# A change to a kernel

A Trainium2 kernel in raw Bass. Each change is traced through the code before it is run; then its result is given, and at the end why.

## The inputs

From the reference program:

~~~python
kernel_name = 'mk_seq_preln_d4_jaxref_r8_49b393'
~~~

The reference program's inputs, by name, type and shape:

~~~text
L0_attn_x: float32 [2, 512, 256]
L0_attn_Wq: float32 [256, 2048]
L0_attn_bq: float32 [2048]
L0_attn_Wk: float32 [256, 2048]
L0_attn_bk: float32 [2048]
L0_attn_Wv: float32 [256, 2048]
L0_attn_bv: float32 [2048]
L0_attn_Wo: float32 [2048, 256]
L0_attn_bo: float32 [256]
L0_ffn_router: float32 [256, 8]
L0_ffn_w_up_gate: float32 [8, 256, 352]
L0_ffn_w_down: float32 [8, 176, 256]
L0_ffn_shared_w_up_gate: float32 [256, 1408]
L0_ffn_shared_w_down: float32 [704, 256]
L1_attn_ln1_w: float32 [256]
L1_attn_ln1_b: float32 [256]
L1_attn_ln2_w: float32 [256]
L1_attn_ln2_b: float32 [256]
L1_attn_time_decay: float32 [256]
L1_attn_time_first: float32 [256]
L1_attn_tmk: float32 [256]
L1_attn_tmv: float32 [256]
L1_attn_tmr: float32 [256]
L1_attn_Wk: float32 [256, 256]
L1_attn_Wv: float32 [256, 256]
L1_attn_Wr: float32 [256, 256]
L1_attn_Wo: float32 [256, 256]
L1_attn_cmk: float32 [256]
L1_attn_cmr: float32 [256]
L1_attn_Wck: float32 [1024, 256]
L1_attn_Wcv: float32 [256, 1024]
L1_attn_Wcr: float32 [256, 256]
L1_ffn_wg: float32 [256, 8]
L1_ffn_fc1_w: float32 [8, 256, 1024]
L1_ffn_fc1_b: float32 [8, 1024]
L1_ffn_fc2_w: float32 [8, 1024, 256]
L1_ffn_fc2_b: float32 [8, 256]
L2_attn_norm_w: float32 [256]
L2_attn_in_proj_w: float32 [1024, 256]
L2_attn_conv_w: float32 [512, 1, 4]
L2_attn_conv_b: float32 [512]
L2_attn_x_proj_w: float32 [33, 512]
L2_attn_dt_w: float32 [512, 1]
L2_attn_dt_b: float32 [512]
L2_attn_A_log: float32 [512, 16]
L2_attn_D_param: float32 [512]
L2_attn_out_proj_w: float32 [256, 512]
L2_ffn_w_gate_up: float32 [2048, 256]
L2_ffn_w_proj: float32 [256, 1024]
L3_attn_wq: float32 [256, 256]
L3_attn_wk: float32 [256, 64]
L3_attn_wv: float32 [256, 64]
L3_attn_wo: float32 [256, 256]
L3_ffn_Wr: float32 [16, 256]
L3_ffn_bias: float32 [16]
L3_ffn_Wg: float32 [16, 256, 128]
L3_ffn_Wu: float32 [16, 256, 128]
L3_ffn_Wd: float32 [16, 128, 256]
L3_ffn_sWg: float32 [256, 128]
L3_ffn_sWu: float32 [256, 128]
L3_ffn_sWd: float32 [128, 256]
~~~

## The kernel

This version passes the check below. Parts that the changes do not touch are left out, as marked.

~~~python
from contextlib import ExitStack
import concourse.bass as bass
from concourse import mybir
import numpy as np
F32 = mybir.dt.float32
F32R = mybir.dt.float32r
BF16 = mybir.dt.bfloat16
U32 = mybir.dt.uint32
ALU = mybir.AluOpType
ACT = mybir.ActivationFunctionType
AX = mybir.AxisListType
P = 128
BATCH, SEQ, DM = 2, 512, 256
TOK = BATCH * SEQ
TT = TOK // P
KT = DM // P
ST = SEQ // P
# ... lines 18 to 30 left out
    def step(self, ins):
        ins.then_inc(self.sem, 1)
        self.n = self.n + 1
    def sync(self):
        self.eng.wait_ge(self.sem, self.n)
def build(nc, t, out):
    ctx = ExitStack()
    with ctx:
        def sb(name, shape, dt=F32):
            return fixed.take(name, shape, dt)
        def sem(name):
            return ctx.enter_context(nc.semaphore(name))
        psum = ctx.enter_context(nc.psum_tensor("psum", [P, 8, 512], F32))
        bank = [psum[:, i, :] for i in range(8)]
# ... lines 45 to 47 left out
            def take(self, name, shape, dt=F32):
                here = self.at
                self.at += (int(np.prod(shape[1:])) * mybir.dt.size(dt) + 31) // 32 * 32
                assert self.at <= self.end, (name, self.at - self.start)
                return nc.alloc_sbuf_tensor_at(name, shape, dt, offset=here)
# ... lines 53 to 72 left out
        before = sb("before", [P, P], BF16)
# ... lines 74 to 98 left out
        w, we = work.fresh(), w_even.fresh()
# ... lines 100 to 132 left out
        s_res = sem("residual_added")
# ... lines 134 to 145 left out
        WB = 3
# ... lines 147 to 161 left out
        s_cleared = sem("slot_rows_cleared_or_m2_c_rows_or_f3_share_rows_stored")
# ... lines 163 to 190 left out
        ffn0.name, ffn0.routed, ffn0.bank, ffn0.count_bank = "f0", 8, 3, 2
# ... lines 192 to 240 left out
        def col_b(name, k):
            return cols_b[:, ROWS_B[name][0] + k:ROWS_B[name][0] + k + 1]
        decay = sb("decay", [P, KT])
        s_rows_b = sem("rows_b_or_f1_fc2_b_loaded")
        we, w = w_even.fresh(), work.fresh()
# ... lines 246 to 302 left out
        CAP1 = 2 * TOK // EXPERTS1
        CT = CAP1 // P
        ex = Layer()
        ex.name, ex.routed, ex.bank, ex.count_bank = "f1", EXPERTS1, 7, 7
# ... lines 307 to 339 left out
        CT2 = CH2 // P
        STATE, TAPS = 16, 4
        w6 = w_odd.fresh()
        we, w = w_even.fresh(), work.fresh()
        in_raw = we.take("m2_in_raw", [P, 2 * CT2, DM])
        out_raw = we.take("m2_out_raw", [P, KT, CH2])
        xp_raw = we.take("m2_x_raw", [2 * STATE + 1, CH2])
# ... lines 347 to 361 stand in the diff
        u2 = w.take("m2_u", [P, CT2, TOK])
        dt2 = w.take("m2_dt", [P, 2, TOK])
        du2 = w.take("m2_dtu", [P, 2, TOK])
        sz2 = w.take("m2_silu_z", [P, 2, TOK])
        xi2 = [w.take(f"m2_in{i}", [P, BATCH, TAPS - 1 + SEQ]) for i in range(2)]
        A2 = w.take("m2_A", [P, 2 * STATE + 1, 2])
        A_exp = w.take("m2_A_exp", [P, CT2, STATE])
# ... lines 369 to 371 left out
        tmp2 = [w.take(f"m2_tmp{i}", [P, 2, TOK]) for i in range(3)]
# ... lines 373 to 380 left out
        for c in range(2):
            turns2.append((outT[:, 2 * c:2 * c + 2, :], [out_raw[:, k, (2 * c + m) * P:(2 * c + m + 1) * P]
                                                         for m in range(2) for k in range(KT)]))
        s_xpT = sem("m2_x_weights_ready")
        s_aexp = sem("m2_A_exp_ready")
        s_in_mm = sem("m2_in_product")
        s_in = sem("m2_in_ready")
        s_conv = sem("m2_conv_ready")
        s_u = sem("m2_u_ready")
        s_ssm_mm = sem("m2_x_product")
        s_bc = sem("m2_bc_steps")
        s_sp_arg = sem("m2_softplus_argument")
        s_sp_fn = sem("m2_softplus_function")
        s_dt = sem("m2_dt_ready")
        s_du, DU_0 = s_h0, 2 * ffn0.routed
        s_du_mm, DU_MM_0 = s_slots_mm, ffn0.routed + EXPERTS1
        s_duT, DUT_0 = s_slots, ffn0.routed + EXPERTS1
        s_B_mm = sem("m2_b_input_turned_back")
        s_cw = [sem(f"m2_c_spread{v}") for v in range(2)]
# ... lines 400 to 405 stand in the diff
        s_z_mm = sem("m2_z_product")
        s_sz = sem("m2_silu_z_ready")
        s_y5 = sem("m2_y_ready")
        s_o5_mm = sem("m2_out_product")
# ... lines 410 to 412 left out
        x_hi = w.take("f2_x_hi", [P, KT, TOK], F32R)
        x_lo = w.take("f2_x_lo", [P, KT, TOK], F32R)
# ... lines 415 to 419 left out
        sumsq = w.take("f2_sum_of_squares", [P, TOK])
# ... lines 421 to 455 left out
        we = w_even.fresh()
# ... lines 457 to 527 left out
        ffn3.name, ffn3.routed, ffn3.bank = "f3", EXPERTS3, 3
# ... lines 529 to 547 left out
        def _(sp):
# ... lines 549 to 628 left out
            sp.wait_ge(s_res, ADDED["f0"])
# ... lines 630 to 648 left out
            sp.wait_ge(s_res, ADDED["m1"])
            load_ternary(0)
            sp.dma_start(fc2_b[:], t["L1_ffn_fc2_b"].rearrange("(a e) d -> a e d", a=1).broadcast_to([P, EXPERTS1, DM])).then_inc(s_rows_b, 16)
# ... lines 652 to 658 left out
            for e in range(EXPERTS1):
# ... lines 660 to 669 left out
                elif e == 3:
                    load_ternary(2)
                elif e == 6:
                    sp.dma_start(in_raw[:], rows("L2_attn_in_proj_w")).then_inc(s_w1, 16)
                    sp.dma_start(out_raw[:], rows("L2_attn_out_proj_w")).then_inc(s_w1, 16)
# ... lines 675 to 682 stand in the diff
                    sp.wait_ge(s_hc, 2 * N - 2)
                n = N % STATE
                sp.dma_start(c_wide[N % 2][:], c_rows[n:n + 1, :].broadcast_to([P, TOK])).then_inc(s_cw[N % 2], 16)
            sp.wait_ge(s_wt, len(turns1) + len(turns2) + len(turns6))
# ... lines 687 to 713 left out
            for n in range(UNITS3):
                if n == 0:
                    sp.wait_ge(s_low3, 2)
                elif n == 1:
                    sp.wait_ge(s_low3, 4)
                elif n == 2:
# ... lines 720 to 727 left out
            sp.dma_start(share_rows, shareT[:]).then_inc(s_cleared, 16)
            sp.wait_ge(s_cleared, 64)
# ... lines 730 to 736 left out
            for c in range(4):
                sp.wait_ge(s_res, ADDED["f3"] - 3 + c)
# ... lines 739 to 741 left out
        def _(pool):
# ... lines 743 to 773 left out
            def put_tokens(g, n):
                pool.wait_ge(s_cleared, 32)
# ... lines 776 to 790 left out
            def sum_squares():
                pool.wait_ge(s_o5_mm, 4)
# ... lines 793 to 805 left out
            def spread_and_states():
                pool.wait_ge(s_norm, TT * 8)
                pool.tensor_tensor(x[:], x[:], xn[:], ALU.add).then_inc(s_sum, 1)
                def state(N, v, i):
                    for c in range(2):
                        pool.wait_ge(s_scan, 2 * N + c + 1)
                        if c == 0:
                            pool.wait_ge(s_cw[v], 16 * i + 16)
                        if not early(N, 1):
                            pool.wait_ge(s_y_mm, 2 * N + c - 1)
                        pool.tensor_tensor(hc2[c][:], h2[c][:], c_wide[v][:].rearrange("p (b s) -> p b s", b=BATCH), ALU.mult
# ... lines 817 to 822 stand in the diff
                for u in range(STACKS3):
                    ch.step(pool.memset(k_stack3[u][:].bitcast(F32), 0.0))
                    ch.step(pool.memset(q_stack3[u][:].bitcast(F32), 0.0))
                ch.sync()
                for c in range(2):
                    for u in range(STACKS3):
                        rows = k_stack3[u][96:128]
                        ins = pool.affine_select(rows, rows.bitcast(F32), pattern=[[-1, REP3], [0, SEQ]], base=-REP3 * c,
                                                 channel_multiplier=1, compare_op=ALU.not_equal, fill=-1.0)
                        if c == 0:
                            ch.step(ins)
                        else:
                            ins.then_inc(s_clear3, 1)
                    ch.sync()
                pool.wait_ge(s_clear3, STACKS3)
            def clear_v():
                pool.wait_ge(s_res, ADDED["f2"])
# ... lines 840 to 872 left out
        def _(pe):
# ... lines 874 to 990 left out
            def open_sums(c):
                pe.matmul(bank[c], ones_bf[0:1, :], zero_row[:], start=True, stop=True)
# ... lines 993 to 1120 left out
            def token_major(wT, src, banks, k_n, done):
                for j in range(TT):
                    for k in range(k_n):
                        mm = pe.matmul(bank[banks + j // 2][:, (j % 2) * DM:(j % 2 + 1) * DM], src[:, k, j * P:(j + 1) * P],
                                       wT[:, k, :], start=(k == 0), stop=(k == k_n - 1))
                    if j % 2:
                        mm.then_inc(done, 1)
# ... lines 1128 to 1221 left out
            def state_space2():
                pe.wait_ge(s_res, ADDED["f1"])
                pe.wait_ge(s_w1, LOADED["m2"])
                turn_weights(turns2)
                for c in range(CT2):
                    mm = pe.transpose(bank[7][:, c * 64:c * 64 + 33], xp_raw[:, c * P:(c + 1) * P], ident[0:33, 0:33])
                mm.then_inc(s_cols_mm, 1)
                pe.wait_ge(s_wt, len(turns1) + len(turns2))
                busy_until_normalised(7, 6, s_norm, 6 * TT, 2)
# ... lines 1231 to 1237 stand in the diff
                            mm = pe.matmul(bank[banks + b], inT[:, k, m * P:(m + 1) * P], xnT[:, k, b * SEQ:(b + 1) * SEQ],
                                           start=(k == 0), stop=(k == KT - 1))
# ... lines 1240 to 1259 stand in the diff
                        mm = pe.transpose(bank[4 + 2 * c + j // 4][:, j % 4 * P:(j % 4 + 1) * P], du2[:, c, j * P:(j + 1) * P], ident[:])
                    mm.then_inc(s_du_mm, 1)
                def turn_back(half, n, c):
                    N = STATE * half + n
                    if n:
                        pe.wait_ge(s_scan, 2 * N + c - 1)
# ... lines 1266 to 1272 stand in the diff
                    mm.then_inc(s_B_mm, 1)
                def add_state(half, n, c):
                    pe.wait_ge(s_hc, 2 * (STATE * half + n) + c + 1)
                    for b in range(BATCH):
                        mm = pe.matmul(bank[2 * c + b], ident[:], hc2[c][:, b, :], start=False, stop=True,
# ... lines 1278 to 1294 stand in the diff
                        if n:
                            add_state(half, n - 1, 1)
                        if n + 1 < STATE:
                            turn_back(half, n + 1, 1)
# ... lines 1299 to 1312 stand in the diff
                busy_until_normalised(8, 6)
                ln_turn(8, xn)
                pe.wait_ge(s_xlo, 8)
                for c in range(4):
                    open_sums(c)
# ... lines 1318 to 1328 left out
                def down(n):
                    b, m = n // MT, n % MT
                    for part, ready in ((h_hi, s_hhi), (h_lo, s_hlo)):
                        pe.wait_ge(ready, n + 1)
                        for j in range(ST):
                            mm = pe.matmul(bank[2 * b + j // 2][:, (j % 2) * DM:(j % 2 + 1) * DM], part[n % 2][:, j * P:(j + 1) * P],
                                           prT[:, m, :], start=False, stop=True, skip_group_check=True)
# ... lines 1336 to 1345 left out
            def attention3():
                busy_until_normalised(9, 6, s_res, ADDED["f2"] - 4)
                ln_turn(9, xn)
                pe.wait_ge(s_w1, LOADED["a3"])
                def project(n, wT, rows, b, bank_):
                    if n < 4:
                        pe.wait_ge(s_xT0, 9 + b)
                        pe.wait_ge(s_xT1, 9 + b)
                    else:
                        pe.wait_ge(s_low3, n - 3)
                    for k in range(KT):
                        mm = pe.matmul(bank[bank_][0:rows], wT[k], xnT[:, k, b * SEQ:(b + 1) * SEQ], start=(k == 0), stop=(k == KT - 1))
                    mm.then_inc(s_qk3_mm, 1)
                wq = [[wq3[:, k, c * P:(c + 1) * P] for k in range(KT)] for c in range(KT)]
                wk = [wk3[:, k, :] for k in range(KT)]
                project(0, wq[0], P, 0, 4)
# ... lines 1362 to 1393 left out
                def turned_scores(n, i):
# ... lines 1395 to 1403 left out
                    for h, j in enumerate(heads):
                        pe.matmul(o[:, h], k_stack3[u][:, j, s0:s0 + P], q_stack3[u][:, s0:], start=(h == 0), stop=False,
                                  skip_group_check=True)
                    pe.matmul(o[:, :, 0:P], ident_bf[:], maskT_bf[:].unsqueeze(1).broadcast_to([P, len(heads), P]),
                              start=False, stop=True, skip_group_check=True).then_inc(s_scT3, 1)
                def attend(n, s):
# ... lines 1410 to 1416 left out
                    for j in range(REP3):
# ... lines 1418 to 1420 left out
                        mm = pe.matmul(bank[6][32 * j:32 * j + 32, s * P:], v_all3[:, b * ST + s, g, :],
                                       probT3[n % 2][:, at:at + wide], start=(s == 0), stop=(s == ST - 1), tile_position=(0, 32 * j),
                                       skip_group_check=True)
                    if s == ST - 1:
                        mm.then_inc(s_pv3, 1)
                def turn_back(n):
                    pe.wait_ge(s_pvT3, n + 1)
                    if n + 2 < UNITS3:
                        pe.wait_ge(s_mrow3, n + 3)
                    if n >= 1:
                        pe.wait_ge(s_o3, n)
                    for j in range(ST):
                        mm = pe.transpose(bank[7][:, j * P:(j + 1) * P], pvT3[:, j * P:(j + 1) * P], ident[:])
                    mm.then_inc(s_back3, 1)
# ... lines 1435 to 1521 left out
        def _(act):
# ... lines 1523 to 1561 left out
            def experts0():
# ... lines 1563 to 1568 left out
                def silu(e):
# ... lines 1570 to 1572 left out
                    act.activation(gate0[e % 2][:, 0, :], bank[4][:, 0:CAP0], ACT.Silu).then_inc(s_gelu, 1)
                    act.wait_ge(s_fc1_mm, 3 * e + 3)
                    act.activation(gate0[e % 2][0:TAIL0, 1, :], bank[6][64:64 + TAIL0, 0:CAP0], ACT.Silu).then_inc(s_gelu, 1)
# ... lines 1576 to 1581 left out
                act.activation(g.small[1][:], g.small[0][:], ACT.Exp).then_inc(g.s_exp, 1)
# ... lines 1583 to 1599 left out
            def copy_turned(jobs):
                for dst, blocks in jobs:
# ... lines 1602 to 1604 left out
                    act.copy(dst, src.rearrange("p (a c) -> p a c", a=dst.shape[1]) if len(dst.shape) == 3 else src).then_inc(s_wt, 1)
            def shifted(m, wname, bname):
                for b in range(BATCH):
                    act.wait_ge(s_turn, KT * BATCH * m + KT * b + 1)
                    act.activation(xp[:, 0, b, 1:], bank[2 * b], ACT.Identity, scale=col_b(wname, 0),
                                   bias=col_b(bname, 0)).then_inc(s_xp[0], 1)
            def recurrence1():
                copy_turned(turns1)
                act.wait_ge(s_cols, 2)
                act.activation(decay[:], cols_b[:, ROWS_B["L1_attn_time_decay"][0]:][:, 0:KT], ACT.Exp).then_inc(s_decay, 1)
                shifted(2, "L1_attn_ln1_w", "L1_attn_ln1_b")
                def exponents(m):
                    for c in range(4):
                        act.wait_ge(s_arg, 4 * m + c + 1)
                        act.activation(tm[c][:], tm[c][:], ACT.Exp).then_inc(s_ex, 1)
                for n, dst in enumerate((kk, vv, sr)):
                    if n == 2:
                        exponents(0)
                    for m in range(KT):
                        act.wait_ge(s_kvr_mm, 4 * n + 2 * m + 2)
                        o = dst[:, m].rearrange("p (b s) -> p b s", b=BATCH)
                        src = psum[:, 4 * (n % 2) + 2 * m:4 * (n % 2) + 2 * m + 2, :]
                        if n < 2:
                            act.copy(o, src).then_inc(s_kvr, 1)
# ... lines 1629 to 1640 left out
            def experts1():
                ln_copy(4)
                act.wait_ge(ex.s_diff, ex.turn)
                act.activation(ex.small[1][:], ex.small[0][:], ACT.Exp).then_inc(ex.s_exp, 1)
                def copy_slots(e):
                    act.wait_ge(s_slots_mm, SLOTS_1 + e + 1)
                    act.copy(slots[e % 2][:], bank[4].rearrange("p (k c) -> p k c", k=KT)).then_inc(s_slots, 1)
                def gelu(e):
                    if e >= 2:
                        act.wait_ge(s_eo_mm, SLOTS_1 + e - 1)
                    for c in range(4):
                        act.wait_ge(s_fc1_mm, FC1_1 + 4 * e + c + 1)
                        for m in range(2):
                            at = FC1B + MT * e + 2 * c + m
                            ins = act.activation(hid1[e % 2][:, 2 * c + m, :], bank[5 + c % 2][:, m * CAP1:(m + 1) * CAP1], ACT.Gelu,
                                                 bias=cols_a[:, at:at + 1])
                        ins.then_inc(s_gelu, 1)
# ... lines 1658 to 1662 left out
            def state_space2():
                copy_turned(turns2)
                act.wait_ge(s_w1, LOADED["m2"])
                act.activation(A_exp[:], A_raw[:], ACT.Exp).then_inc(s_aexp, 1)
# ... lines 1667 to 1678 stand in the diff
                def decay_of(half, n, c):
                    N = STATE * half + n
                    if n:
                        act.wait_ge(s_scan, 2 * N + c - 1)
                    else:
                        act.wait_ge(s_dt, 2 * half + c + 1)
                    act.activation(dec2[c][:].rearrange("p b s -> p (b s)"), dt2[:, c], ACT.Exp,
                                   scale=A2[:, N, c:c + 1]).then_inc(s_dec, 1)
# ... lines 1687 to 1693 stand in the diff
                        ins = act.mul(duB[:, n % 2, j, :], duT[:, j, :], bc_cols[:, j, n:n + 1])
                    ins.then_inc(s_duB, 1)
                def copy_input(half, c):
                    act.wait_ge(s_du_mm, DU_MM_0 + 2 * half + c + 1)
# ... lines 1698 to 1723 stand in the diff
                            decay_of(half, n, 0)
                        if n + 1 < STATE:
                            scale_input(half, n + 1, 1)
                        if n:
# ... lines 1728 to 1734 stand in the diff
                    act.wait_ge(s_qk3_mm, n + 1)
                    act.activation(dst[0], bank[bank_][0:dst[0].shape[0]], ACT.Copy, scale=scale).then_inc(s_high3, 1)
                def exponent(n, i):
                    t_, heads = JOBS3[i]
# ... lines 1739 to 1742 left out
                    act.activation(probT3[n % 2][:, PROB3[i]:PROB3[i] + wide], bank[TURNED3[at % 3]][:, 0:wide], ACT.Exp
                                   ).then_inc(s_exp3, 1)
                for n in range(UNITS3 + 2):
                    if 2 <= n:
# ... lines 1747 to 1749 left out
                        act.copy(pvT3[:], bank[6]).then_inc(s_pvT3, 1)
# ... lines 1751 to 1753 left out
                for c in range(4):
                    act.wait_ge(s_oT3_mm, c + 1)
                    act.copy(o3T[:, c % 2, (c // 2) * SEQ:(c // 2 + 1) * SEQ], bank[c]).then_inc(s_oT3, 1)
            def ternary2():
                copy_turned(turns6)
                for b in range(BATCH):
                    for k in range(KT):
                        act.wait_ge(s_turn, KT * BATCH * 6 + KT * b + k + 1)
                        act.copy(x_hi[:, k, b * SEQ:(b + 1) * SEQ], bank[2 * b + k]).then_inc(s_xhi, 1)
                for n in range(BATCH * MT):
# ... lines 1764 to 1767 left out
                    act.activation(silu6[i][:], bank[4 + 2 * i], ACT.Silu).then_inc(s_silu6, 1)
# ... lines 1769 to 1772 left out
                    act.copy(h_hi[i][:], h6[i][:]).then_inc(s_hhi, 1)
# ... lines 1774 to 1779 left out
            def experts3():
                g = ffn3
                act.wait_ge(s_res, ADDED["a3"])
# ... lines 1783 to 1788 left out
                for b in range(BATCH):
                    act.activation(logitsT[:, b * SEQ:(b + 1) * SEQ], bank[6 + b][0:EXPERTS3], ACT.Identity, bias=bias_col[:]).then_inc(s_cols, 1)
                for s in range(len(g.steps)):
# ... lines 1792 to 1794 left out
                    if s == 0:
                        act.wait_ge(g.s_diff, g.turn)
                        act.activation(g.small[1][:], g.small[0][:], ACT.Exp).then_inc(g.s_exp, 1)
            experts3()
        @block.vector
        def _(dve):
# ... lines 1801 to 1859 left out
            def heads(i, last=False):
                for u in range(2):
                    for b in range(BATCH):
                        n = 4 * i + 2 * u + b
                        for r, j in enumerate((3, 2, 0, 1)):
# ... lines 1865 to 1867 left out
                            ins = dve.tensor_reduce(nmax[:, j:j + 1], o, AX.X, ALU.max, negate=True)
# ... lines 1869 to 1875 left out
                        for r, j in enumerate((3, 2, 0, 1)):
                            o = prob[:, T_AT[j]:T_AT[j] + (j + 1) * P]
                            ins = dve.tensor_scalar(o, o, rinv[:, j:j + 1], None, ALU.mult)
# ... lines 1879 to 1920 left out
            def choose(g):
# ... lines 1922 to 1934 left out
                for e in range(g.routed):
                    ins = dve.tensor_tensor_scan(g.chosen[:, 1, 1:, e], ones_bf[:, 0:n - 1], g.chosen[:, 0, 0:n - 1, e], 0.0,
# ... lines 1937 to 1962 left out
            def combine(g, c):
                dve.wait_ge(s_taken[c], g.taken0 + 16 * 4)
                for r in range(2):
                    for j in (2 * c, 2 * c + 1):
                        ins = dve.scalar_tensor_tensor(x[:, j, :], g.taken[:, r, j, :], g.share[:, r, j:j + 1], x[:, j, :], ALU.mult, ALU.add)
# ... lines 1968 to 1991 left out
            def wide_mul(g, s):
# ... lines 1993 to 1998 left out
                ins = dve.tensor_tensor(g.h[s % 2][0:r, :], g.silu[s % 2][0:r, :], up[0:r], ALU.mult)
                if m is not None:
# ... lines 2001 to 2003 left out
                    ins = dve.tensor_tensor(g.h[s % 2][:], g.h[s % 2][:], g.share[m % WB][:], ALU.mult)
# ... lines 2005 to 2088 left out
            def recurrence1():
# ... lines 2090 to 2152 left out
                for c in range(4):
# ... lines 2154 to 2157 left out
                    dve.tensor_tensor(x[:, 2 * c:2 * c + 2, :], x[:, 2 * c:2 * c + 2, :], o, ALU.add).then_inc(s_res, 1)
            def experts1():
# ... lines 2160 to 2164 left out
                def quantise(c):
# ... lines 2166 to 2173 left out
                    ch.step(dve.tensor_tensor(tern2[:], tern2[:], w_bf[:], ALU.subtract))
# ... lines 2175 to 2188 left out
                    ch.step(dve.tensor_tensor(o, o, tern2[:], ALU.subtract))
# ... lines 2190 to 2192 left out
                    ch.step(dve.tensor_tensor(tern2[:], o, w_bf[:], ALU.subtract))
# ... lines 2194 to 2198 left out
                for e in range(EXPERTS1):
# ... lines 2200 to 2205 left out
                    dve.tensor_tensor(eo[u][:], psum[:, 2 * u:2 * u + 2, 0:DM], fc2_b[:, e:e + 1, :].broadcast_to([P, CT, DM]), ALU.add
                                      ).then_inc(s_eo, 1)
                for c in range(4):
                    combine(g, c).then_inc(s_res, 1)
                    dve.wait_ge(s_res, ADDED["m1"] + c + 1)
# ... lines 2211 to 2216 left out
            def state_space2():
                normalise_twice(6, x, xn, xb2)
                dve.wait_ge(s_aexp, 1)
                ch.step(dve.memset(A2[:, 2 * STATE:, :], 0.0))
# ... lines 2221 to 2249 stand in the diff
                    N = STATE * half + n
                    if n + 1 < STATE:
                        ch.step(scale_last(n + 1))
                    for c in range(2):
                        dve.wait_ge(s_B_mm, 2 * N + c + 1)
                        dve.wait_ge(s_dec, 2 * N + c + 1)
                        if N:
                            dve.wait_ge(s_hc, 2 * N + c - 1)
# ... lines 2258 to 2314 stand in the diff
                for b in range(BATCH):
                    for k in range(KT):
                        dve.wait_ge(s_xhi, 4 + 2 * b + k + 1)
                        o = slice(b * SEQ, (b + 1) * SEQ)
                        dve.tensor_tensor(x_lo[:, k, o], bank[2 * b + k], x_hi[:, k, o].bitcast(F32), ALU.subtract).then_inc(s_xlo, 1)
                for n in range(BATCH * MT):
# ... lines 2321 to 2327 left out
                    dve.tensor_tensor(h_lo[i][:], h6[i][:], h_hi[i][:].bitcast(F32), ALU.subtract).then_inc(s_hlo, 1)
# ... lines 2329 to 2333 left out
                for j in range(TT):
                    ins = dve.scalar_tensor_tensor(x[:, j, :], bank[j // 2][:, (j % 2) * DM:(j % 2 + 1) * DM], inv6[:, j:j + 1],
                                                   x[:, j, :], ALU.mult, ALU.add)
                    if j % 2:
                        ins.then_inc(s_res, 1)
            ternary2()
            def attention3():
                layernorm(9, x, xn, s_res, ADDED["m2"] + 1)
                ln_copy(7)
                for n, (dst, bank_, scale) in enumerate(QK3):
                    dve.wait_ge(s_high3, n + 1)
                    dve.scalar_tensor_tensor(dst[1], bank[bank_][0:dst[1].shape[0]], scale, dst[0].bitcast(F32), ALU.mult, ALU.subtract
# ... lines 2346 to 2360 left out
                def max_rows(n):
# ... lines 2362 to 2369 left out
                    dve.tensor_tensor(parts[:, :, REP3:], m[:], parts[:, :, 0:REP3].bitcast(F32), ALU.subtract).then_inc(s_mparts3, 1)
# ... lines 2371 to 2394 left out
                for c in range(4):
                    o = x[:, 2 * c:2 * c + 2, :]
                    dve.wait_ge(s_wo3_mm, c + 1)
                    dve.tensor_tensor(o, o, bank[4 + c].rearrange("p (j d) -> p j d", j=2), ALU.add).then_inc(s_res, 1)
# ... lines 2399 to 2461 left out
~~~

## The check

Each version is built for the chip and then run in the instruction-level simulator with its race detector on. The run must end, and the outputs must be finite and agree with the reference within bounds. A version can fail by a data race, a semaphore race, a deadlock, NaN or inf, wrong values, a read of memory that it has not written, or a refusal by the build. The simulator fills memory that was never written with NaN and refuses most reads of bytes that still belong to an earlier tile. The race detector takes semaphore waits and drains, with what follows from them, as order. Queue order serves between TensorE's matmuls and transposes, except in the row-tile case below; on another engine it does not order a compute instruction's write after an earlier compute instruction's read, whatever the distance. It also counts as data races, when nothing orders them, two engines on one PSUM bank and 32-partition quadrant, reads included; two matmuls from different row tiles of one tiling mode into one bank and quadrant; and two Pool instructions in which different Q7 cores both read or both write the same 16 partitions, the cores being counted from each operand's start partition. A wait on an engine's compute instruction covers its earlier compute instructions. Most reads of SBUF or PSUM bytes last written under another tensor's name are refused, padding included.

## Change 1, to the kernel above

~~~diff
--- before.py
+++ after.py
@@ -347,15 +347,16 @@
         A_raw = we.take("m2_A_log", [P, CT2, STATE])
         conv_w = we.take("m2_conv_w", [P, CT2, TAPS])
         inT = we.take("m2_inT", [P, KT, 2 * CH2])
-        bcT = we.take("m2_xT_bc", [P, CT2, 2 * STATE])
+        XROWS = 2 * STATE + 1
+        xpT = we.take("m2_xT", [P, CT2, XROWS])
         we = w_even.fresh()
         duT = we.take("m2_dtuT", [P, TT, 2 * P])
-        bc_f = we.take("m2_bc_f", [2 * STATE, TOK])
+        bcd = we.take("m2_bc_dt", [XROWS, TOK])
         bc_cols = we.take("m2_bcT", [P, TT, 2 * STATE])
         outT = w6.take("m2_outT", [P, CT2, DM])
         c_wide = [w6.take(f"m2_c{v}", [P, TOK]) for v in range(2)]
         c_rows = nc.dram_tensor("m2_c_rows", (STATE, TOK), F32, kind="Internal").ap()
-        dtT = w6.take("m2_xT_dt", [P, CT2, P])
+        dt_row = w6.take("m2_dt_row", [XROWS, P])
         dt_raw = w6.take("m2_dt_raw", [P, TOK])
         duB = w6.take("m2_b_inputT", [P, 2, TT, 2 * P])
         assert w6.at <= w6_t.start
@@ -400,6 +401,8 @@
         s_dec = sem("m2_decay_ready")
         s_duB = sem("m2_b_input_scaled")
         SCALED = TT - 1
+        def scaled(half, n, b):
+            return 2 * (STATE * half + n) + b + 1 - half - (n > 0)
         s_scan = sem("m2_state_ready")
         s_hc = sem("m2_state_c_ready")
         s_y_mm = sem("m2_state_summed")
@@ -675,8 +678,8 @@
                     sp.dma_start(xp_raw[:], t["L2_attn_x_proj_w"]).then_inc(s_w1, 16)
                     sp.dma_start(A_raw[:], rows("L2_attn_A_log")).then_inc(s_w1, 16)
                     sp.dma_start(conv_w[:], t["L2_attn_conv_w"].rearrange("(m p) a c -> p m (a c)", p=P)).then_inc(s_w1, 16)
-            sp.wait_ge(s_bc, 1)
-            sp.dma_start(c_rows, bc_f[STATE:2 * STATE, :]).then_inc(s_cleared, 16)
+            sp.wait_ge(s_bc, BATCH)
+            sp.dma_start(c_rows, bcd[STATE:2 * STATE, :]).then_inc(s_cleared, 16)
             sp.wait_ge(s_cleared, 48)
             for N in range(2 * STATE):
                 if N >= 2:
@@ -817,6 +820,11 @@
                                            ).then_inc(s_hc, 1)
                 for half in range(2):
                     states(pool, half, state)
+                    if half == 0:
+                        for c in range(2):
+                            pool.wait_ge(s_y5, c + 1)
+                            pool.wait_ge(s_sz, 2 + c + 1)
+                            pool.tensor_tensor(u2[:, c], u2[:, c], sz2[:, c], ALU.mult).then_inc(s_y5, 1)
             def clear_stacks():
                 pool.wait_ge(s_o5_mm, 4)
                 pool.wait_ge(s_norm, TT * 9)
@@ -1231,7 +1239,7 @@
                 ln_turn(7, xb2)
                 pe.wait_ge(s_xT0, 8)
                 pe.wait_ge(s_xT1, 8)
-                pe.wait_ge(s_xpT, 1)
+                pe.wait_ge(s_xpT, 3)
                 def project(m, banks, done):
                     for b in range(BATCH):
                         for k in range(KT):
@@ -1240,20 +1248,23 @@
                     mm.then_inc(done, 1)
                 for c in range(CT2):
                     if c >= 2:
-                        pe.wait_ge(s_in, c - 1)
+                        pe.wait_ge(s_in, 2 * c - 3)
                     project(c, 4 + 2 * (c % 2), s_in_mm)
                 for c in range(CT2):
                     pe.wait_ge(s_u, c + 1)
                     for b in range(BATCH):
-                        src = u2[:, c, b * SEQ:(b + 1) * SEQ]
-                        pe.matmul(bank[2 + b], dtT[:, c, :], src, start=(c == 0), stop=(c == CT2 - 1))
-                        mm = pe.matmul(bank[b][0:2 * STATE], bcT[:, c], src, start=(c == 0), stop=(c == CT2 - 1))
-                mm.then_inc(s_ssm_mm, 1)
-                pe.wait_ge(s_bc, 1)
+                        mm = pe.matmul(bank[b][0:XROWS], xpT[:, c], u2[:, c, b * SEQ:(b + 1) * SEQ], start=(c == 0), stop=(c == CT2 - 1))
+                        if c == CT2 - 1:
+                            mm.then_inc(s_ssm_mm, 1)
+                for b in range(BATCH):
+                    pe.wait_ge(s_bc, b + 1)
+                    pe.matmul(bank[2 + b], dt_row[:], bcd[:, b * SEQ:(b + 1) * SEQ], start=True, stop=True).then_inc(s_ssm_mm, 1)
                 for j in range(TT):
-                    mm = pe.transpose(bank[4][:, j * 2 * STATE:(j + 1) * 2 * STATE], bc_f[:, j * P:(j + 1) * P],
+                    mm = pe.transpose(bank[0][:, j * 2 * STATE:(j + 1) * 2 * STATE], bcd[0:2 * STATE, j * P:(j + 1) * P],
                                       ident[0:2 * STATE, 0:2 * STATE])
                 mm.then_inc(s_cols_mm, 1)
+                for c in range(2):
+                    project(CT2 + 2 + c, 4 + 2 * c, s_z_mm)
                 def turn_input(half, c):
                     pe.wait_ge(s_du, DU_0 + 3 * half + c + 1)
                     for j in range(TT):
@@ -1266,7 +1277,8 @@
                     elif c == 0:
                         pe.wait_ge(s_du, DU_0 + 3 * half + 3)
                     for b in range(BATCH):
-                        pe.wait_ge(s_duB, 2 * N + b + 1)
+                        if n or b == 0:
+                            pe.wait_ge(s_duB, scaled(half, n, b))
                         for j in range(b * ST, (b + 1) * ST):
                             mm = pe.transpose(bank[4 + 2 * c + b][:, j % ST * P:(j % ST + 1) * P],
                                               duB[:, n % 2, j, c * P:(c + 1) * P], ident[:])
@@ -1278,17 +1290,13 @@
                                        skip_group_check=True)
                     mm.then_inc(s_y_mm, 1)
                 for half in range(2):
-                    if half:
-                        pe.wait_ge(s_sz, 2)
-                    pe.wait_ge(s_bc, 2)
                     for c in range(2):
+                        pe.wait_ge(s_sz, 2 * half + c + 1)
                         turn_input(half, c)
-                    if half:
-                        pe.wait_ge(s_y5, 2)
+                    for c in range(2):
+                        turn_back(half, 0, c)
                     for c in range(4):
                         open_sums(c)
-                    for c in range(2):
-                        turn_back(half, 0, c)
                     for n in range(STATE):
                         if n + 1 < STATE:
                             turn_back(half, n + 1, 0)
@@ -1299,14 +1307,26 @@
                         add_state(half, n, 0)
                     add_state(half, STATE - 1, 1)
                     pe.wait_ge(s_scan, 2 * STATE * (half + 1))
-                    for c in range(2):
-                        project(CT2 + 2 * half + c, 4 + 2 * c, s_z_mm)
+                    if half == 0:
+                        for c in range(2):
+                            project(CT2 + c, 4 + 2 * c, s_z_mm)
+                def out_product(ks, last):
+                    for j in range(TT):
+                        for k in ks:
+                            mm = pe.matmul(bank[4 + j // 2][:, (j % 2) * DM:(j % 2 + 1) * DM], u2[:, k, j * P:(j + 1) * P],
+                                           outT[:, k, :], start=(k == 0), stop=(k == CT2 - 1), skip_group_check=True)
+                        if last and j % 2:
+                            mm.then_inc(s_o5_mm, 1)
+                pe.wait_ge(s_y5, 4)
+                out_product((0, 1), False)
+                pe.wait_ge(s_y5, 7)
+                out_product((2,), False)
                 pe.wait_ge(s_y5, 8)
-                token_major(outT, u2, 0, CT2, s_o5_mm)
+                out_product((3,), True)
             def ternary2():
                 pe.wait_ge(s_tern, 3)
                 pe.wait_ge(s_y5, 8)
-                pe.wait_ge(s_sz, 4)
+                pe.wait_ge(s_sz, 6)
                 pe.wait_ge(s_res, ADDED["m2"])
                 turn_weights(turns6)
                 pe.wait_ge(s_wt, len(turns1) + len(turns2) + len(turns6))
@@ -1667,12 +1687,15 @@
                 for b in range(BATCH):
                     act.wait_ge(s_turn, KT * BATCH * 5 + KT * b + 1)
                     act.mul(xnT[:, 0, b * SEQ:(b + 1) * SEQ], bank[2 * b], col_b("L2_attn_norm_w", 0)).then_inc(s_xT0, 1)
+                act.wait_ge(s_xpT, 2)
                 for c in range(CT2 + 1):
                     if c < CT2:
                         act.wait_ge(s_in_mm, c + 1)
                         if c >= 2:
                             act.wait_ge(s_conv, c - 1)
                         act.copy(xi2[c % 2][:, :, TAPS - 1:], psum[:, 4 + 2 * (c % 2):6 + 2 * (c % 2), :]).then_inc(s_in, 1)
+                        act.wait_ge(s_in, 2 * c + 1)
+                        act.mul(u2[:, c].rearrange("p (b s) -> p b s", b=BATCH), xi2[c % 2][:, :, 0:SEQ], conv_w[:, c, 0:1]).then_inc(s_in, 1)
                     if c > 0:
                         act.wait_ge(s_conv, c)
                         act.activation(u2[:, c - 1], u2[:, c - 1], ACT.Silu, bias=col_b("L2_attn_conv_b", c - 1)).then_inc(s_u, 1)
@@ -1687,7 +1710,9 @@
                 def scale_input(half, n, b):
                     N = STATE * half + n
                     if n == 0:
-                        act.wait_ge(s_duT, DUT_0 + 4 * half + 2 + b + 1)
+                        act.wait_ge(s_duT, DUT_0 + 4 * half + 3)
+                    elif n == 1 and b == 1:
+                        act.wait_ge(s_duT, DUT_0 + 4 * half + 4)
                     elif n > 1 and b == 0:
                         act.wait_ge(s_B_mm, 2 * N - 2)
                     for j in range(b * ST, min((b + 1) * ST, SCALED)):
@@ -1698,26 +1723,32 @@
                     for b in range(BATCH):
                         act.copy(duT[:, b * ST:(b + 1) * ST, c * P:(c + 1) * P],
                                  bank[4 + 2 * c + b].rearrange("p (j d) -> p j d", j=ST)).then_inc(s_duT, 1)
-                def gate_z(half):
+                for half in range(2):
+                    act.wait_ge(s_sp_arg, 1)
+                    for c in range(2):
+                        m = 2 * half + c
+                        act.activation(du2[:, c], dt_raw[:], ACT.Abs, scale=col_b("L2_attn_dt_w", m), bias=col_b("L2_attn_dt_b", m)
+                                       ).then_inc(s_sp_fn, 1)
+                        act.wait_ge(s_sp_fn, 6 * half + 2 * c + 1)
+                        act.activation(du2[:, c], du2[:, c], ACT.Exp, scale=-1.0).then_inc(s_sp_fn, 1)
+                    for c in range(2):
+                        act.wait_ge(s_sp_arg, 1 + 2 * half + c + 1)
+                        if half:
+                            act.wait_ge(s_hc, 2 * STATE - 1 + c)
+                        act.activation(tmp2[1][:, c], tmp2[0][:, c], ACT.Ln).then_inc(s_sp_fn, 1)
                     for c in range(2):
                         act.wait_ge(s_z_mm, 2 * half + c + 1)
-                        act.activation(sz2[:, c].rearrange("p (b s) -> p b s", b=BATCH), psum[:, 4 + 2 * c:6 + 2 * c, :],
-                                       ACT.Silu).then_inc(s_sz, 1)
-                for half in range(2):
-                    for c in range(2):
-                        act.wait_ge(s_sp_arg, 4 * half + c + 1)
-                        act.activation(du2[:, c], du2[:, c], ACT.Exp).then_inc(s_sp_fn, 1)
-                    for c in range(2):
-                        act.wait_ge(s_sp_arg, 4 * half + 2 + c + 1)
-                        act.activation(tmp2[1][:, c], tmp2[0][:, c], ACT.Ln).then_inc(s_sp_fn, 1)
-                    if half:
-                        gate_z(0)
-                    act.wait_ge(s_bc, 2)
-                    for c in range(2):
-                        decay_of(half, 0, c)
-                        copy_input(half, c)
+                        z = psum[:, 4 + 2 * c:6 + 2 * c, :]
+                        if half:
+                            act.activation(sz2[:, c].rearrange("p (b s) -> p b s", b=BATCH), z, ACT.Silu).then_inc(s_sz, 1)
+                        else:
+                            act.copy(xi2[c][:, :, 0:SEQ], z).then_inc(s_sz, 1)
+                    copy_input(half, 0)
+                    decay_of(half, 0, 0)
+                    copy_input(half, 1)
+                    act.wait_ge(s_bc, BATCH + 1)
                     scale_input(half, 0, 0)
-                    scale_input(half, 0, 1)
+                    decay_of(half, 0, 1)
                     scale_input(half, 1, 0)
                     for n in range(STATE):
                         if n:
@@ -1728,7 +1759,9 @@
                             decay_of(half, n, 1)
                         if n + 2 < STATE:
                             scale_input(half, n + 2, 0)
-                gate_z(1)
+                for c in range(2):
+                    act.wait_ge(s_sz, c + 1)
+                    act.activation(xi2[c][:, :, 0:SEQ], xi2[c][:, :, 0:SEQ], ACT.Silu).then_inc(s_sz, 1)
             def attention3():
                 ln_copy(7)
                 for n, (dst, bank_, scale) in enumerate(QK3):
@@ -2221,29 +2254,31 @@
                 ch.step(dve.tensor_scalar(A2[:, 0:2 * STATE, :].rearrange("p (f n) c -> p f c n", f=2),
                                           A_exp[:].rearrange("p (f c) n -> p f c n", f=2), -1.0, None, ALU.mult))
                 for i in range(2):
-                    ch.step(dve.memset(xi2[i][:, :, 0:TAPS - 1], 0.0))
+                    dve.memset(xi2[i][:, :, 0:TAPS - 1], 0.0).then_inc(s_xpT, 1)
                 dve.wait_ge(s_cols_mm, 3)
                 turned = bank[7][:, 0:256].rearrange("p (c n) -> p c n", c=CT2)
-                ch.step(dve.tensor_copy(bcT[:], turned[:, :, 0:2 * STATE]))
+                ch.step(dve.memset(dt_row[:], 0.0))
                 ch.sync()
-                dve.tensor_copy(dtT[:], turned[:, :, 2 * STATE:2 * STATE + 1].broadcast_to([P, CT2, P])).then_inc(s_xpT, 1)
+                ch.step(dve.memset(dt_row[2 * STATE:XROWS, :], 1.0))
+                ch.sync()
+                dve.tensor_copy(xpT[:], turned[:, :, 0:XROWS]).then_inc(s_xpT, 1)
                 for b in range(BATCH):
                     dve.wait_ge(s_turn, KT * BATCH * 5 + KT * b + 2)
                     dve.tensor_scalar(xnT[:, 1, b * SEQ:(b + 1) * SEQ], bank[2 * b + 1], col_b("L2_attn_norm_w", 1), None,
                                       ALU.mult).then_inc(s_xT1, 1)
                 for c in range(CT2):
                     o = u2[:, c].rearrange("p (b s) -> p b s", b=BATCH)
-                    dve.wait_ge(s_in, c + 1)
-                    ch.step(dve.tensor_scalar(o, xi2[c % 2][:, :, 0:SEQ], conv_w[:, c, 0:1], None, ALU.mult))
+                    dve.wait_ge(s_in, 2 * c + 2)
                     for j in range(1, TAPS):
-                        ch.sync()
+                        if j > 1:
+                            ch.sync()
                         ins = dve.scalar_tensor_tensor(o, xi2[c % 2][:, :, j:j + SEQ], conv_w[:, c, j:j + 1], o, ALU.mult, ALU.add)
                         if j < TAPS - 1:
                             ch.step(ins)
                     ins.then_inc(s_conv, 1)
-                dve.wait_ge(s_ssm_mm, 1)
-                dve.tensor_copy(bc_f[:].rearrange("p (b s) -> p b s", b=BATCH), psum[0:2 * STATE, 0:2, :]).then_inc(s_bc, 1)
-                ch.step(dve.tensor_copy(dt_raw[:].rearrange("p (b s) -> p b s", b=BATCH), psum[:, 2:4, :]))
+                for b in range(BATCH):
+                    dve.wait_ge(s_ssm_mm, b + 1)
+                    dve.tensor_copy(bcd[:, b * SEQ:(b + 1) * SEQ], bank[b][0:XROWS]).then_inc(s_bc, 1)
                 def scale_last(n):
                     return dve.tensor_scalar(duB[:, n % 2, SCALED, :], duT[:, SCALED, :], bc_cols[:, SCALED, n:n + 1], None, ALU.mult)
                 def state(half, n):
@@ -2258,57 +2293,73 @@
                         for b in range(BATCH):
                             ins = dve.tensor_tensor_scan(h2[c][:, b], dec2[c][:, b], bank[4 + 2 * c + b], 0.0, ALU.mult, ALU.add)
                         ins.then_inc(s_scan, 1)
-                def gated_sums(half):
-                    dve.wait_ge(s_y_mm, 2 * STATE * (half + 1))
+                def skip_sums(half):
                     for c in range(2):
                         o = u2[:, 2 * half + c].rearrange("p (b s) -> p b s", b=BATCH)
+                        dve.wait_ge(s_y_mm, 2 * STATE * (half + 1) - 1 + c)
                         dve.scalar_tensor_tensor(o, o, col_b("L2_attn_D_param", 2 * half + c), psum[:, 2 * c:2 * c + 2, :],
                                                  ALU.mult, ALU.add).then_inc(s_y5, 1)
-                    dve.wait_ge(s_y5, 4 * half + 2)
-                    for c in range(2):
-                        dve.wait_ge(s_sz, 2 * half + c + 1)
-                        dve.tensor_tensor(u2[:, 2 * half + c], u2[:, 2 * half + c], sz2[:, c], ALU.mult).then_inc(s_y5, 1)
                 for half in range(2):
                     t1, t2, t3 = tmp2
-                    ch.sync()
+                    if half == 0:
+                        for b in range(BATCH):
+                            dve.wait_ge(s_ssm_mm, BATCH + b + 1)
+                            ins = dve.tensor_copy(dt_raw[:, b * SEQ:(b + 1) * SEQ], bank[2 + b])
+                            if b == 0:
+                                ch.step(ins)
+                        ins.then_inc(s_sp_arg, 1)
+                        dve.wait_ge(s_sp_arg, 1)
+                        ch.sync()
                     for c in range(2):
                         m = 2 * half + c
                         ch.step(dve.tensor_scalar(dt2[:, c], dt_raw[:], col_b("L2_attn_dt_w", m), col_b("L2_attn_dt_b", m), ALU.mult, ALU.add))
-                        ch.sync()
-                        dve.scalar_tensor_tensor(du2[:, c], dt2[:, c], -1.0, dt2[:, c], ALU.mult, ALU.min).then_inc(s_sp_arg, 1)
                     if half == 0:
                         dve.wait_ge(s_cols_mm, 4)
-                        dve.tensor_copy(bc_cols[:], bank[4][:, 0:TT * 2 * STATE].rearrange("p (j n) -> p j n", j=TT)).then_inc(s_bc, 1)
-                    else:
-                        dve.wait_ge(s_hc, 2 * STATE)
-                        dve.wait_ge(s_y_mm, 2 * STATE)
-                    for c in range(2):
-                        dve.wait_ge(s_sp_fn, 4 * half + c + 1)
+                        dve.tensor_copy(bc_cols[:], bank[0][:, 0:TT * 2 * STATE].rearrange("p (j n) -> p j n", j=TT)).then_inc(s_bc, 1)
+                    def rest_of(c):
+                        dve.wait_ge(s_sp_fn, 6 * half + 2 * c + 2)
+                        if half:
+                            dve.wait_ge(s_scan, 2 * STATE - 1 + c)
                         dve.tensor_scalar(t1[:, c], du2[:, c], 1.0, None, ALU.add).then_inc(s_sp_arg, 1)
-                    for c in range(2):
-                        dve.wait_ge(s_sp_arg, 4 * half + 2 + c + 1)
+                        dve.wait_ge(s_sp_arg, 1 + 2 * half + c + 1)
+                        if half:
+                            dve.wait_ge(s_y_mm, 2 * STATE - 1 + c)
                         ch.step(dve.scalar_tensor_tensor(t3[:, c], t1[:, c], -1.0, du2[:, c], ALU.add, ALU.subtract))
-                    ch.sync()
-                    for c in range(2):
-                        dve.wait_ge(s_sp_fn, 4 * half + 2 + c + 1)
-                        ch.step(dve.tensor_tensor(t2[:, c], t2[:, c], t3[:, c], ALU.subtract))
+                    def positive_part(c):
                         ch.sync()
-                        dve.scalar_tensor_tensor(dt2[:, c], dt2[:, c], 0.0, t2[:, c], ALU.max, ALU.add).then_inc(s_dt, 1)
+                        ch.step(dve.scalar_tensor_tensor(t3[:, c], dt2[:, c], 0.0, t3[:, c], ALU.max, ALU.subtract))
+                    def times_u(c):
+                        ch.sync()
+                        dve.wait_ge(s_sp_fn, 6 * half + 4 + c + 1)
+                        dve.tensor_tensor(dt2[:, c], t2[:, c], t3[:, c], ALU.add).then_inc(s_dt, 1)
                         dve.wait_ge(s_dt, 2 * half + c + 1)
                         dve.tensor_tensor(du2[:, c], dt2[:, c], u2[:, 2 * half + c], ALU.mult).then_inc(s_du, 1)
+                    rest_of(0)
+                    positive_part(0)
+                    rest_of(1)
+                    times_u(0)
+                    positive_part(1)
+                    times_u(1)
                     if half:
-                        gated_sums(0)
-                    dve.wait_ge(s_bc, 2)
+                        skip_sums(0)
+                    dve.wait_ge(s_bc, BATCH + 1)
                     dve.wait_ge(s_duT, DUT_0 + 4 * half + 4)
-                    scale_last(0).then_inc(s_du, 1)
+                    for j in range(ST, TT):
+                        ins = dve.tensor_scalar(duB[:, 0, j, :], duT[:, j, :], bc_cols[:, j, 0:1], None, ALU.mult)
+                    ins.then_inc(s_du, 1)
                     for n in range(STATE):
                         state(half, n)
-                gated_sums(1)
+                skip_sums(1)
+                dve.wait_ge(s_y5, 6)
+                for c in range(2):
+                    dve.wait_ge(s_sz, 4 + c + 1)
+                    o = u2[:, 2 + c].rearrange("p (b s) -> p b s", b=BATCH)
+                    dve.tensor_tensor(o, o, xi2[c][:, :, 0:SEQ], ALU.mult).then_inc(s_y5, 1)
                 dve.wait_ge(s_sum, 2)
                 for c in range(4):
                     o = x[:, 2 * c:2 * c + 2, :]
                     dve.wait_ge(s_o5_mm, c + 1)
-                    dve.tensor_tensor(o, o, bank[c].rearrange("p (j d) -> p j d", j=2), ALU.add).then_inc(s_res, 1)
+                    dve.tensor_tensor(o, o, bank[4 + c].rearrange("p (j d) -> p j d", j=2), ALU.add).then_inc(s_res, 1)
             state_space2()
             def ternary2():
                 layernorm(8, x, xn, s_res, ADDED["f1"] + 1)
~~~

### Trace

1. Inventory, in diff order.
- Tiles: `xpT`, `bcd` and `dt_row` replace `bcT`, `bc_f` and `dtT`. The new `scaled()` counts `s_duB`.
- sp: waits `s_bc >= 2`, then stores `bcd[16:32]`.
- pool: after half 0 it multiplies `u2[:, c]` by `sz2[:, c]`, raising `s_y5`.
- pe: a 33-row product to banks 0-1, dt to banks 2-3, B/C columns to bank 0. z of chunks 2, 3 comes first and z of 0, 1 after half 0. `out_product` is split over k into banks 4-7.
- act: first convolution tap, Abs/Exp/Ln softplus, z copied to `xi2`, late Silu.
- dve: `dt_row` fill, `bcd` copies, reordered softplus, `skip_sums`, last gate, residual from banks 4-7.

2. Are `dt_row` and `bcd` written before they are read? `dt_row` gets memset 0.0 over 33 rows, `ch.sync()`, then 1.0 on `[32:33]`, `ch.sync()`, all ahead of the copy that makes `s_xpT` 3. PE waits for 3. Start partition 32 matches the quadrant. `bcd` is copied from `bank[b][0:XROWS]` after `s_ssm_mm` b+1, and PE waits `s_bc` b+1. Row 32 times one plus zeros gives dt on all rows. The two `xi2` border memsets also raise `s_xpT`, and act waits for 2 before using the borders.

3. Convolution counts: act raises `s_in` twice per chunk, to 2c+1 and 2c+2, and waits 2c+1 between them. dve waits 2c+2. PE at c=2 waits 1 and at c=3 waits 3, which are the copies of chunks 0 and 1. Rewriting `xi2` at c=2 waits `s_conv` 1. These agree.

4. Bank reuse: z of chunks 2, 3 goes to banks 4-7 after PE has waited `s_u` 4, which follows act's copies of chunks 2 and 3. The transposes into bank 0 follow `s_bc` 2. `open_sums(0)` rewrites bank 0 after `turn_back`, whose `s_duB` wait follows act's `s_bc >= 3`, so dve's read of the columns is done. Banks 2-3 were read before `s_du` rose. In half 1 `turn_back(1, 0, 0)` waits `DU_0 + 6`, raised after `skip_sums(0)` on dve, so its reads of banks 0-3 are covered.

5. `scaled`: increments run n=0 b=0 → 1; n=1 b=0 → 2; n=1 b=1 → 3; n=2 b=0 → 4. The formula gives scaled(0,1,0)=2, scaled(0,1,1)=3, scaled(0,2,0)=4. Half 0 ends at 31, and scaled(1,0,0)=32. For n=0, b=1 dve writes j 4..7 and `s_du` 3 covers it. The count holds.

6. Softplus counts: `s_sp_fn` per half is Abs, Exp, Abs, Exp, Ln, Ln, so Exp is 2 and 4 and Ln is 5 and 6. dve waits 6*half+2c+2 and 6*half+4+c+1. `s_sp_arg` is 1 for `dt_raw`, then 2, 3 and 4, 5; act waits 1+2*half+c+1. The arithmetic max(dt,0) - (t1-1-e) + ln(t1) is softplus. No waiting cycle appears: half 0 z is projected before `turn_input`, and act copies it before `copy_input`.

7. `s_y5`: who raises it, and can a wait be met by another raise? dve in `skip_sums(0)` raises it for c=0 and c=1 back to back. Pool runs `pool.wait_ge(s_y5, c + 1)`, `pool.wait_ge(s_sz, 2 + c + 1)`, then a multiply with `.then_inc(s_y5, 1)`.
- c=0: the wait for 1 is met by dve's first sum. Pool multiplies chunk 0 and adds one.
- c=1: the wait for 2 should mean dve's second sum. But dve's first sum (1) plus Pool's own first multiply (1) is also 2.

8. Does another wait force dve's second sum before Pool's first increment? Pool c=0 also waits `s_sz` 3 and c=1 waits 4. Those are act's half 1 Silu into `sz2`, which wait only `s_z_mm` 3 and 4, raised by PE after `s_scan` 32. Act's preceding Ln depends on `s_sp_arg` and `s_hc`, not on `skip_sums`. dve's second sum waits `s_y_mm` 32 and its own queue, neither tied to Pool's multiply. So Pool's first increment and dve's second are unordered, and either brings the value to 2. If Pool's comes first, Pool reads and writes `u2[:, 1]` while dve is still updating it. dve will probably be sooner in time, but order by semaphores is missing. This stays open as a semaphore race.

9. Later thresholds: PE waits 4. dve's `skip_sums(1)` waits `s_y_mm` 63 and up, behind Pool's half 1 `s_hc` increments, which cover Pool's earlier gates. So 4 is exact, and dve's wait for 6, then 7 and 8, are all ordered. Only the threshold 2 is ambiguous.

10. `out_product` in banks 4-7: j=0 and j=1 share bank 4, columns 0-255 and 256-511. `out_product((0, 1), False)` issues j=0 k=0 start, j=0 k=1, then j=1 k=0 with `start=True`. The Trainium skill's PSUM page says a first matmul clears the written bits of the whole 2 KiB bank on the quadrants it writes, keeping the data. At `out_product((2,), False)` the j=0 matmul finds clear bits and overwrites, losing k=0 and k=1. Then k=3 adds. All even j hold only two of four chunks, while odd j are complete. The removed `token_major` finished every k for one j before the next start. `skip_group_check=True` silences the group check. The values are wrong on every schedule.

11. Final gate: `xi2` is rewritten by act's Silu after its own `s_sz` waits, and dve reads it after 5 and 6. Residual reads of banks 4-7 wait `s_o5_mm` c+1. Those close.

12. Weighing: two faults stand. The lost partial sums are certain but appear only at the output comparison. The ambiguous `s_y5 >= 2` on Pool is met earlier, in half 1, and rests on missing order rather than timing, so the race detector should report it during the run. The forecast is a semaphore race, with wrong values next if the detector accepts that wait.

Verdict before the run: it fails with a semaphore race (chance of passing: 3 in 100).

### Result

The version failed with a semaphore race.

~~~text
SemaphoreRace: Pool (I-1321) waits for semaphore $221 m2_y_ready >= 2, which can be met by DVE (I-11080) (incremented it to 2) and also by Pool (I-1319) (incremented it to 3): on hardware the wait may pass after either.
~~~

## Trying a fix

Steps 7 and 8 found it: Pool's I-1321 is the c=1 wait on `s_y5` ($221) for 2; DVE's I-11080 is the second skip sum, Pool's I-1319 its first gate. One wait for 2 before both gates cures it. Step 10's lost sums need one `start` per bank.

~~~diff
--- before.py
+++ after.py
@@ -822,6 +822,6 @@
                     states(pool, half, state)
                     if half == 0:
+                        pool.wait_ge(s_y5, 2)
                         for c in range(2):
-                            pool.wait_ge(s_y5, c + 1)
                             pool.wait_ge(s_sz, 2 + c + 1)
                             pool.tensor_tensor(u2[:, c], u2[:, c], sz2[:, c], ALU.mult).then_inc(s_y5, 1)
@@ -1315,5 +1315,5 @@
                         for k in ks:
                             mm = pe.matmul(bank[4 + j // 2][:, (j % 2) * DM:(j % 2 + 1) * DM], u2[:, k, j * P:(j + 1) * P],
-                                           outT[:, k, :], start=(k == 0), stop=(k == CT2 - 1), skip_group_check=True)
+                                           outT[:, k, :], start=(k == 0 and j % 2 == 0), stop=(k == CT2 - 1), skip_group_check=True)
                         if last and j % 2:
                             mm.then_inc(s_o5_mm, 1)
~~~

Before Pool's first gate only DVE's two skip sums can raise `s_y5`, so 2 is exact; Pool's increments follow the wait, and thresholds 4 to 8 keep their totals. In banks 4-7 the even j clears the bits once, the odd j overwrites at k=0, and all later k add. No cycle arises, since `skip_sums(0)` needs nothing from the gates. The risk left is a hidden half 1 ordering fault in left-out lines. Chance of passing: 85 in 100.

The patched version passed the check.

The run confirms that the two hunks together pass, not on a chip, where the version was not run. The wait cures the missing order. It gives up one overlap: Pool's first gate can no longer start between DVE's two skip sums. The `start` hunk keeps the split of `out_product` and cures the lost sums by the bank rule, but no run tested it alone. The printed lines show no other place to mend.

## Why change 1 failed

Rule, from the message and the check: an increment that a wait does not count, but that could meet it in place of one it counts, must be ordered after the wait, or after the increments that the wait counts. Pool's first gate is ordered neither after the c=1 wait nor after DVE's second sum. Before the change, DVE did both the sums and the gates, and was alone in raising `s_y5`, with one wait for both sums ahead of its own gates.

A second rule, from the PSUM page named in step 10: a group that is still open must not share its bank and quadrants with a later `start=True`. `token_major` closed each j before the next.

On a chip, Pool could multiply `u2[:, 1]` while DVE still updates it, giving wrong values. DVE's second sum directly follows its first and would likely finish before Pool's multiply, so whether a run is harmed is unsettled (not run).

The trace in hindsight. Steps 7 and 8 decided it, and both hold. The result settles the doubt that step 8 left: the detector does refuse that wait.

Recounted: `scaled` gives 31 at the end of half 0 and 32 at the start of half 1, and DVE's `s_sp_fn` thresholds in half 0 are 2, 4, 5, 6.

Step 9 leans on left-out lines for how Pool's half 1 states are issued. Step 10's lost sums in banks 4-7 are a second fault, which the first run stopped short of showing. The patched version does not have it, since the odd j no longer opens its bank again.

To carry over. When work moves to an engine that both waits on and raises a semaphore shared with another engine, recount each threshold with that engine's own earlier increments included, and check that every increment the threshold does not count comes after the wait or after the increments it counts. When a product is split over k, recheck which matmul clears each bank's written bits.
